# A change to a kernel

A Trainium2 kernel in Tile for eight cores. Each change is traced through the code before it is run; then its result is given, and at the end why.

## The inputs

From the reference program:

~~~python
kernel_name = 'mk_conv_preact_d1_conv_nchw384_r2_6287c4'
_drawn_inputs = setup_float32
def setup_float32(seed: int=0):
    np.random.seed(seed)
    _w = jnp.asarray
    def _rec_inputs():
        import jax
        import jax.numpy as jnp
        _gk = jax.random.key(0)
        x = -0.0001538 + 1 * jax.random.normal(jax.random.fold_in(_gk, 1), (16, 192, 32, 32), jnp.float32)
        return x
    x = _rec_inputs()
    def _L0_conv_setup():
        import jax, jax.numpy as jnp
        import numpy as np
        DIM = 192
        DIM_HEAD = 32
        NUM_HEAD = DIM // DIM_HEAD
        SCALE = DIM_HEAD ** (-0.5)
        key = jax.random.key(0)
        k1, k2, k3, k4 = jax.random.split(key, 4)
        x = jax.random.normal(k1, (16, DIM, 32, 32), dtype=jnp.float32)
        qkv_w = jax.random.normal(k2, (3 * DIM, DIM), dtype=jnp.float32) * DIM ** (-0.5)
        proj_w = jax.random.normal(k3, (DIM, DIM), dtype=jnp.float32) * DIM ** (-0.5)
        proj_b = jax.random.normal(k4, (DIM,), dtype=jnp.float32) * 0.01
        return {'x': x, 'qkv_w': qkv_w, 'proj_w': proj_w, 'proj_b': proj_b}
    _L0_conv_all = _L0_conv_setup()
    _L0_conv_in = {k: v for k, v in _L0_conv_all.items() if k in ('qkv_w', 'proj_w', 'proj_b')}
    del _L0_conv_all
    return {'x': x, 'L0_conv_qkv_w': _L0_conv_in['qkv_w'], 'L0_conv_proj_w': _L0_conv_in['proj_w'], 'L0_conv_proj_b': _L0_conv_in['proj_b']}
def setup_float32(seed=0):
    import zlib
    import numpy as np
    out = dict(_drawn_inputs(seed))
    spreads = {}
    factors = {'L0_conv_proj_b': 6.007}
    for name, (base, spread) in spreads.items():
        noise = np.random.default_rng([zlib.crc32(name.encode()), seed]).standard_normal(out[name].shape)
        drawn = base * np.exp(spread * noise) if base else spread * noise
        out[name] = jnp.asarray(drawn.astype(out[name].dtype))
    for name, factor in factors.items():
        out[name] = (out[name] * factor).astype(out[name].dtype)
    return out
def setup_inputs():
    return {k: jnp.asarray(v).astype(jnp.bfloat16) for k, v in setup_float32(0).items()}
~~~

## The kernel

This version passes the check below.

~~~python
import numpy as np
import ml_dtypes
from concourse import mybir
from concourse.libnrt import PhysicalAddress, get_dma_mask_from_physical, logical_to_physical_core_id
BF16 = mybir.dt.bfloat16
F32 = mybir.dt.float32
ACT = mybir.ActivationFunctionType
ALU = mybir.AluOpType
AX = mybir.AxisListType
ENG = mybir.EngineType
NB = 2
H = 96
N = 1024
QC = 256
KB = 8
NG = 8
SINGLE = 43
PAIRED = ((1, 3, 5, 7),) + ((3, 5, 7),) * 4 + ((1, 5, 7),) * 2 + ((3, 5),)
UNPAIRED = tuple(tuple(k for k in range(8) if k not in p and k + 1 not in p) for p in PAIRED)
ND = tuple(3 * (len(p) + len(u)) for p, u in zip(PAIRED, UNPAIRED))
SCALE = 32 ** -0.5
EPS = 1e-5
def input_shard_spec():
    return {"x": (("core_a", "core_b", "hbm"), None, None, None)}
def _constants():
    bf = np.zeros((128, 128 + 96), np.float32)
    bf[:, 0:128] = np.eye(128)
    for j in range(3):
        bf[:, 128 + 42 * j:128 + 42 * j + (10, 10, 12)[j]] = 1.0
    g = np.zeros((128, 2 * 96 + 32), np.float32)
    for p in range(128):
        for c in range(192):
            if c // 6 == p // 4:
                g[p, c] = 1.0 / 6.0
    g[96:128, 192:224] = np.eye(32)
    return np.concatenate([bf.astype(ml_dtypes.bfloat16), g.view(ml_dtypes.bfloat16)], axis=1)
def kernel(tc, ins, outs):
    nc = tc.nc
    x, wqkv, wp, pb = (ins["x"], ins["L0_conv_qkv_w"], ins["L0_conv_proj_w"], ins["L0_conv_proj_b"])
    out = outs[0]
    cst_d = nc.inline_tensor(_constants(), name="cst")
    xv = x.rearrange("b (h p) a w -> b p h (a w)", h=2)
    outv = out.rearrange("(r b) (h p) a w -> b h p r (a w)", b=2, h=2)
    with (
        tc.sbuf_pool(name="const", bufs=1) as cp,
        tc.sbuf_pool(name="big", bufs=1) as bp,
        tc.sbuf_pool(name="work", bufs=2) as wk,
        tc.sbuf_pool(name="ptp", bufs=8) as ptp,
        tc.sbuf_pool(name="psp", bufs=4) as psp,
        tc.psum_pool(name="sps", bufs=2) as sps,
        tc.psum_pool(name="odps", bufs=1) as odps,
        tc.psum_pool(name="otps", bufs=1) as otps,
    ):
        recv = [bp.tile([H, 8, 512], BF16, name=f"recv{g}") for g in range(NG)]
        with tc.collective(
            replica_groups=[list(range(8))], shared_outs=[r[:] for r in recv], sems=NG
        ) as cc:
          with tc.manual_schedule():
            xt = [bp.tile([H, 2, N], BF16, name=f"x{b}") for b in range(NB)]
            wn = cp.tile([H, 6, 192], BF16, name="wn")
            wpn = cp.tile([H, 2, 192], BF16, name="wpn")
            cst = cp.tile([128, 224 + 448], BF16, name="cst_s")
            cbf = cst[:, 0:224]
            cg = cst[:, 224:672].bitcast(F32)
            pbt = cp.tile([H, 2], BF16, name="pbt")
            xs = [bp.tile([128, 1536], BF16, name=f"xs{b}") for b in range(NB)]
            epst = cp.tile([H, 1], F32, name="epst")
            nc.gpsimd.memset(epst[:], EPS)
            zero = cp.tile([128, 512], BF16, name="zero")
            nc.vector.memset(zero[:], 0.0)
            nc.scalar.preload_act_table_set("natural_log_exp_and_others")
            xsv = x.rearrange("b c a w -> b (c a w)").rearrange("b (p f) -> b p f", p=128)
            nc.sync.dma_start(out=xs[0][:], in_=xsv[0])
            nc.scalar.dma_start(out=cst[:], in_=cst_d[:, :])
            nc.sync.dma_start(out=wn[:].rearrange("p k c -> p (k c)"), in_=wqkv.rearrange("(p k) c -> p (k c)", p=H))
            nc.sync.dma_start(out=xt[0][:], in_=xv[0])
            nc.sync.dma_start(out=wpn[:].rearrange("p k c -> p (k c)"), in_=wp.rearrange("(p k) c -> p (k c)", p=H))
            nc.sync.dma_start(out=xs[1][:], in_=xsv[1])
            nc.sync.dma_start(out=xt[1][:], in_=xv[1])
            nc.sync.dma_start(out=pbt[:], in_=pb.rearrange("(k p) -> p k", p=H))
            ident = cbf[:H, 0:96]
            wt = cp.tile([128, 2, 576], BF16, name="wt")
            nc.gpsimd.memset(wt[H:128], 0.0)
            wpt = cp.tile([H, 2, 192], BF16, name="wpt")
            xn = [bp.tile([128, 2, N], BF16, name=f"xn{b}") for b in range(NB)]
            for b in range(NB):
                nc.gpsimd.memset(xn[b][H:128], 0.0)
            gstat = [bp.tile([128, 2, 2], F32, name=f"gs{b}") for b in range(NB)]
            bst = [bp.tile([128, 3, 6], F32, name=f"bst{b}") for b in range(NB)]
            def gn_stats(b, c):
                nc.vector.bn_stats(out=bst[b][:, c, :], in_=xs[b][:, c * 512:(c + 1) * 512])
            def gn_aggr(b, n):
                m = gstat[b][:, 0, :]
                nc.vector.bn_aggr(out=m, in_=bst[b][:, 0:n])
                nc.vector.scalar_tensor_tensor(out=m[:, 1:2], in0=m[:, 0:1], scalar=m[:, 0:1], in1=m[:, 1:2],
                                               op0=ALU.mult, op1=ALU.add)
            def gn_sums_act(b):
                junk = wk.tile([128, 2, 512], BF16, name="gnjunk", bufs=1)
                m = gstat[b][:, 1, :]
                nc.scalar.activation(out=junk[:, 0], in_=xs[b][:, 1024:1536], func=ACT.Copy, scale=1.0 / 1024, accum_out=m[:, 0:1])
                nc.scalar.activation(out=junk[:, 1], in_=xs[b][:, 1024:1536], func=ACT.Square, scale=1.0 / 32, accum_out=m[:, 1:2])
            def gn_coeffs(b):
                ps = otps.tile([H, 2, 2, 2], F32, name="oth")
                n = 2 if b == 0 else 1
                for hh in range(2):
                    nc.tensor.matmul(out=ps[:, hh, 0:n, :].rearrange("p n k -> p (n k)"), lhsT=cg[:, hh * 96:hh * 96 + 96],
                                     rhs=gstat[b][:, 0:n, :].rearrange("p n k -> p (n k)"), start=True, stop=True)
                gm = wk.tile([H, 2, 2], F32, name="gm")
                if n == 2:
                    nc.vector.tensor_reduce(out=gm[:], in_=ps[:].rearrange("p h n k -> p h k n"), axis=AX.X, op=ALU.add)
                else:
                    nc.vector.tensor_scalar(out=gm[:], in0=ps[:, :, 0, :], scalar1=1.5, scalar2=None, op0=ALU.mult)
                var = wk.tile([H, 2], F32, name="gnvar")
                for hh in range(2):
                    nc.vector.scalar_tensor_tensor(out=var[:, hh:hh + 1], in0=gm[:, hh, 0:1], scalar=gm[:, hh, 0:1],
                                                   in1=gm[:, hh, 1:2], op0=ALU.mult, op1=ALU.subtract)
                rs = wk.tile([H, 2], F32, name="gnrs")
                nc.vector.tensor_scalar(out=var[:], in0=var[:], scalar1=-1.0, scalar2=0.0, op0=ALU.mult, op1=ALU.max)
                if b == 0:
                    lg = wk.tile([H, 2], F32, name="gnln")
                    nc.scalar.activation(out=lg[:], in_=var[:], func=ACT.Ln, bias=epst[:, 0:1])
                    nc.scalar.activation(out=rs[:], in_=lg[:], func=ACT.Exp, scale=-0.5)
                else:
                    half = wk.tile([H, 2], F32, name="gnhalf")
                    nc.gpsimd.memset(half[:], -0.5)
                    nc.gpsimd.tensor_scalar(out=var[:], in0=var[:], scalar1=EPS, scalar2=None, op0=ALU.add)
                    nc.gpsimd.tensor_tensor(out=rs[:], in0=var[:], in1=half[:], op=ALU.pow)
                nb = wk.tile([H, 2], F32, name="gnnb")
                if b == 0:
                    nc.vector.scalar_tensor_tensor(out=nb[:], in0=gm[:, :, 0], scalar=-1.0, in1=rs[:], op0=ALU.mult, op1=ALU.mult)
                else:
                    nc.gpsimd.tensor_tensor(out=nb[:], in0=gm[:, :, 0], in1=rs[:], op=ALU.mult)
                    nc.gpsimd.tensor_scalar(out=nb[:], in0=nb[:], scalar1=-1.0, scalar2=None, op0=ALU.mult)
                return rs, nb
            def gn_apply(eng, b, hh, rs, nb, c0, c1):
                eng.tensor_scalar(out=xn[b][0:H, hh, c0:c1], in0=xt[b][:, hh, c0:c1],
                                  scalar1=rs[:, hh:hh + 1], scalar2=nb[:, hh:hh + 1], op0=ALU.mult, op1=ALU.add)
            kt = [[bp.tile([H, 2, QC], BF16, name=f"kt{b}_{c}") for c in range(4)] for b in range(NB)]
            qt = [[bp.tile([H, 2, QC], BF16, name=f"qt{b}_{c}") for c in range(4)] for b in range(NB)]
            vt = [[bp.tile([128, 2, 192], BF16, name=f"vt{b}_{c}") for c in range(4)] for b in range(NB)]
            def qk_mm(ps, b, c, w0):
                for hh in range(2):
                    for ch in range(2):
                        nc.tensor.matmul(out=ps[:, hh * QC:(hh + 1) * QC],
                                         lhsT=wt[:, ch, w0 + hh * 96:w0 + hh * 96 + 96],
                                         rhs=xn[b][:, ch, c * QC:(c + 1) * QC], start=ch == 0, stop=ch == 1)
            def k_item(b, c):
                ps = otps.tile([H, 512], F32, name="oth")
                qk_mm(ps, b, c, 192)
                nc.vector.tensor_copy(out=kt[b][c][:].rearrange("p h q -> p (h q)"), in_=ps[:])
            def q_item(b, c):
                ps = otps.tile([H, 512], F32, name="oth")
                qk_mm(ps, b, c, 0)
                nc.vector.tensor_copy(out=qt[b][c][:].rearrange("p h q -> p (h q)"), in_=ps[:])
            def v_item(b, pr):
                ps = otps.tile([128, 2, 256], F32, name="oth")
                for k in range(2):
                    t0 = (pr * 2 + k) * 128
                    for ch in range(2):
                        nc.tensor.matmul(out=ps[:, k, 0:192], lhsT=xn[b][:, ch, t0:t0 + 128],
                                         rhs=wt[:, ch, 384:576], start=ch == 0, stop=ch == 1)
                nc.vector.tensor_copy(out=vt[b][pr][:], in_=ps[:, :, 0:192])
            def unit(u):
                return u // 32, (u // 8) % 4, u % 8
            s_tiles, p_tiles, ps_tiles, od_tiles, at_tiles = {}, {}, {}, {}, {}
            def qk(u):
                b, c, kb = unit(u)
                st = sps.tile([128, 3, 2, QC], F32, name="sps")
                s_tiles[u] = st
                for hh in range(2):
                    for j in range(3):
                        nc.tensor.matmul(out=st[:, j, hh, :],
                                         lhsT=kt[b][kb // 2][32 * j:32 * j + 32, hh, (kb % 2) * 128:(kb % 2) * 128 + 128],
                                         rhs=qt[b][c][32 * j:32 * j + 32, hh, :], start=True, stop=True)
            def expo(u):
                pt = ptp.tile([128, 3, 2, QC], BF16, name="pt")
                p_tiles[u] = pt
                nc.scalar.activation(out=pt[:].rearrange("p a b c -> p (a b c)"),
                                     in_=s_tiles[u][:].rearrange("p a b c -> p (a b c)"), func=ACT.Exp, scale=SCALE)
            def pair_add(u):
                t = psp.tile([128, 3, 512], BF16, name="psum2")
                ps_tiles[u] = t
                nc.vector.tensor_tensor(out=t[:].rearrange("p a b -> p (a b)"),
                                        in0=p_tiles[u - 1][:].rearrange("p a b c -> p (a b c)"),
                                        in1=p_tiles[u][:].rearrange("p a b c -> p (a b c)"), op=ALU.add)
            dq = []
            dcount = {}
            def av(u):
                b, c, kb = unit(u)
                g = u // 8
                if kb == 0:
                    od_tiles[g] = odps.tile([128, 512], F32, name="od")
                    dcount[g] = 0
                od = od_tiles[g]
                v = vt[b][kb // 2]
                def d_one():
                    if dq:
                        src, j = dq.pop(0)
                        nc.tensor.matmul(out=od[96:128, :], lhsT=cbf[:, 128 + 32 * j:160 + 32 * j], rhs=src(j),
                                         start=dcount[g] == 0, stop=dcount[g] == ND[g] - 1, skip_group_check=True,
                                         tile_position=(0, 96))
                        dcount[g] += 1
                if kb in UNPAIRED[g]:
                    dq.extend((lambda j: p_tiles[u][:, j].rearrange("p a b -> p (a b)"), j) for j in range(3))
                elif kb in PAIRED[g]:
                    dq.extend((lambda j: ps_tiles[u][:, j, :], j) for j in range(3))
                for hh in range(2):
                    d_one()
                    for j in range(3):
                        h = hh * 3 + j
                        nc.tensor.matmul(out=od[32 * j:32 * j + 32, hh * QC:(hh + 1) * QC],
                                         lhsT=v[:, kb % 2, 32 * h:32 * h + 32],
                                         rhs=p_tiles[u][:, j, hh, :], start=(kb == 0 and hh == 0),
                                         stop=(kb == 7), skip_group_check=True, tile_position=(0, 32 * j))
                while kb == 7 and dq:
                    d_one()
            ods_tiles, rt_tiles, rb_tiles = {}, {}, {}
            def od_copy(g):
                t = wk.tile([128, 512], F32, name="ods")
                ods_tiles[g] = t
                nc.vector.tensor_copy(out=t[:], in_=od_tiles[g][:])
            def recip(g):
                tp = otps.tile([128, 4, 32], F32, name="oth")
                for k in range(4):
                    nc.tensor.transpose(out=tp[:, k, :], in_=ods_tiles[g][96:128, k * 128:(k + 1) * 128],
                                        identity=cg[96:128, 192:224])
                rt = wk.tile([128, 4, 3], BF16, name="rt")
                with nc.allow_low_precision(reason="bf16 softmax denominators"):
                    nc.vector.reciprocal(out=rt[:], in_=tp[:, :, 0:30:10])
                re = wk.tile([128, 4, 3, 32], BF16, name="re")
                nc.vector.tensor_copy(out=re[:], in_=rt[:].unsqueeze(3).broadcast_to([128, 4, 3, 32]))
                rt_tiles[g] = re
            def norm(g):
                rb = otps.tile([H, 512], F32, name="oth")
                rt = rt_tiles[g]
                for k in range(4):
                    nc.tensor.matmul(out=rb[:, k * 128:(k + 1) * 128],
                                     lhsT=rt[:, k].rearrange("p a b -> p (a b)"),
                                     rhs=cbf[:, 0:128], start=True, stop=True)
                at = wk.tile([H, 2, QC], BF16, name="at", bufs=3)
                at_tiles[g] = at
                nc.vector.tensor_tensor(out=at[:].rearrange("p h q -> p (h q)"), in0=ods_tiles[g][0:96, :], in1=rb[:], op=ALU.mult)
            def proj(g):
                b, c = g // 4, g % 4
                ps = otps.tile([H, 2, QC], F32, name="oth")
                for oh in range(2):
                    for ih in range(2):
                        nc.tensor.matmul(out=ps[:, oh, :], lhsT=wpt[:, ih, oh * 96:oh * 96 + 96],
                                         rhs=at_tiles[g][:, ih, :], start=ih == 0, stop=ih == 1)
                y = bp.tile([H, 2, QC], BF16, name=f"y{g}")
                for oh in range(2):
                    nc.vector.scalar_tensor_tensor(out=y[:, oh, :], in0=ps[:, oh, :], scalar=pbt[:, oh:oh + 1],
                                                   in1=xt[b][:, oh, c * QC:(c + 1) * QC], op0=ALU.add, op1=ALU.add)
                return y
            def send(g, y):
                b, c = g // 4, g % 4
                yf = y[:].rearrange("p h q -> p (h q)")
                for arm in tc.SwitchCoreId([ENG.Pool, ENG.SP], n=128):
                    base = arm.logical - arm.logical % 8
                    r = arm.logical % 8
                    if r:
                        dst = PhysicalAddress.from_phys(logical_to_physical_core_id(base))
                        cc.remote_dma(recv[g][:, r, :], yf, remote_sem=cc.sems[g], pid=dst.pnc, routing_id=dst.rid,
                                      dma_engine_mask=get_dma_mask_from_physical(arm.pa.phys, dst.phys))
                    else:
                        inc = sum(get_dma_mask_from_physical(logical_to_physical_core_id(base + k), arm.pa.phys).bit_count()
                                  for k in range(1, 8))
                        if g == 0:
                            cc.wait_entry_barrier(synchronizes=[recv[0][:]])
                        for h in range(2):
                            nc.sync.dma_start(out=outv[b, h, :, 0, c * QC:(c + 1) * QC], in_=y[:, h, :])
                        cc.wait_inc(cc.sems[g], inc, acquire=[recv[g][:]])
                        rv = recv[g][:].rearrange("p r (h q) -> p r h q", h=2)
                        for h in range(2):
                            nc.sync.dma_start(out=outv[b, h, :, 1:8, c * QC:(c + 1) * QC], in_=rv[:, 1:8, h, :])
            def copy_w(eng, ch, c0, c1, tp):
                n = (c1 - c0) // 6
                eng(out=wt[0:H, ch, c0:c1].rearrange("c (p k) -> c p k", k=6),
                    in_=tp[:, ch, 0:576].rearrange("c (k p) -> c p k", k=6)[:, c0 // 6:c1 // 6, :])
            def warm(n):
                for _ in range(n):
                    nc.tensor.matmul(out=wps[:], lhsT=zero[:, 0:128], rhs=zero[:], start=True, stop=True)
            wps = odps.tile([128, 512], F32, name="od")
            warm(9)
            tp = sps.tile([H, 3, 1024], BF16, name="sps")
            gn_stats(0, 0)
            gn_sums_act(0)
            gn_stats(0, 1)
            gn_aggr(0, 2)
            for ch in range(2):
                for k in range(6):
                    nc.tensor.transpose(out=tp[:, ch, k * 96:(k + 1) * 96], in_=wn[:, k, ch * 96:(ch + 1) * 96],
                                        identity=ident)
            for ch in range(2):
                copy_w(nc.scalar.copy, ch, 0, 384, tp)
            rs, nb = gn_coeffs(0)
            warm(7)
            gn_apply(nc.vector, 0, 0, rs, nb, 0, 256)
            nc.scalar.activation(out=xn[0][0:H, 1, 0:256], in_=xt[0][:, 1, 0:256], func=ACT.Identity, scale=rs[:, 1:2], bias=nb[:, 1:2])
            for ch in range(2):
                copy_w(nc.scalar.copy, ch, 384, 576, tp)
            pk = [sps.tile([H, 512], F32, name="sps") for _ in range(2)]
            qk_mm(pk[0], 0, 0, 192)
            qk_mm(pk[1], 0, 0, 0)
            warm(3)
            nc.scalar.copy(out=kt[0][0][:].rearrange("p h q -> p (h q)"), in_=pk[0][:])
            gn_apply(nc.vector, 0, 0, rs, nb, 256, 512)
            gn_apply(nc.vector, 0, 1, rs, nb, 256, 512)
            nc.vector.tensor_copy(out=qt[0][0][:, 0, :], in_=pk[1][:, 0:256])
            nc.scalar.copy(out=qt[0][0][:, 1, :], in_=pk[1][:, 256:512])
            for hh in range(2):
                gn_apply(nc.vector, 0, hh, rs, nb, 512, 1024)
            def wp_item():
                tp2 = otps.tile([H, 2, 192], BF16, name="oth")
                for k in range(2):
                    for ch in range(2):
                        nc.tensor.transpose(out=tp2[:, ch, k * 96:(k + 1) * 96], in_=wpn[:, k, ch * 96:(ch + 1) * 96],
                                            identity=ident)
                for ch in range(2):
                    nc.vector.tensor_copy(out=wpt[:, ch, :].rearrange("c (p k) -> c p k", k=2),
                                          in_=tp2[:, ch, :].rearrange("c (k p) -> c p k", k=2))
            items = {}
            def at_period(i, f, *a):
                items.setdefault(i, []).append((f, a))
            for i, it in ((0, (k_item, 0, 1)), (1, (v_item, 0, 0)), (2, (k_item, 0, 2)), (3, (k_item, 0, 3)),
                          (4, (v_item, 0, 1)), (5, (q_item, 0, 1)), (6, (v_item, 0, 2)), (7, (wp_item,)),
                          (8, (v_item, 0, 3)), (10, (q_item, 0, 2)), (15, (q_item, 0, 3))):
                at_period(i, *it)
            for k in range(3):
                at_period(5 + k, gn_stats, 1, k)
            at_period(8, gn_aggr, 1, 3)
            for i in (1, 2):
                at_period(i, warm, 2)
            co = {}
            def coeffs1():
                co[1] = gn_coeffs(1)
            def apply1(hh):
                gn_apply(nc.gpsimd, 1, hh, co[1][0], co[1][1], 0, N)
            at_period(9, coeffs1)
            at_period(9, apply1, 0)
            at_period(9, apply1, 1)
            for i, it in ((16, (k_item, 1, 0)), (17, (q_item, 1, 0)), (18, (k_item, 1, 1)), (23, (k_item, 1, 2)),
                          (24, (k_item, 1, 3)), (25, (v_item, 1, 0)), (26, (v_item, 1, 1)),
                          (31, (v_item, 1, 2)), (32, (q_item, 1, 1)), (33, (v_item, 1, 3)), (41, (q_item, 1, 2)), (47, (q_item, 1, 3))):
                at_period(i, *it)
            NU = NG * 8
            avs = {i: [i - 3] for i in range(3, SINGLE)}
            avs.update({i: [i - 4, i - 3] for i in range(SINGLE + 1, NU - 1, 2)})
            avs.update({NU - 1: [NU - 4], NU: [NU - 3, NU - 2], NU + 1: [NU - 1]})
            qk(0)
            for i in range(NU + 2):
                if i + 1 < NU:
                    qk(i + 1)
                if i < NU:
                    expo(i)
                early = i < SINGLE
                g = i // 8 - 1
                if 8 <= i < NU and i % 8 == 3 + early:
                    recip(g)
                if early and i % 8 == 3:
                    for f, a in items.pop(i, []):
                        f(*a)
                if 8 <= i < NU and not early and i % 8 == 5:
                    send(g, proj(g))
                for u in avs.get(i, []):
                    av(u)
                    if u % 8 == 7:
                        od_copy(u // 8)
                if 8 <= i < NU and i % 8 == 4 + early:
                    norm(g)
                if early and 8 <= i and i % 8 == 6:
                    send(g, proj(g))
                for f, a in items.pop(i, []):
                    f(*a)
                if 0 < i <= NU and (i - 1) % 8 in PAIRED[(i - 1) // 8]:
                    pair_add(i - 1)
            recip(NG - 1)
            norm(NG - 1)
            send(NG - 1, proj(NG - 1))
~~~

## The check

Each version is built for the chip and then run in the instruction-level simulator with its race detector on. The run must end, and the outputs must be finite and agree with the reference within bounds. A version can fail by a data race, a semaphore race, a deadlock, NaN or inf, wrong values, a read of memory that it has not written, or a refusal by the build. The simulator fills memory that was never written with NaN and refuses most reads of bytes that still belong to an earlier tile. Tile gives a tile its slot at its first write; tiles of one tag take their slots in the order in which the code first writes them, while other ready work may be reordered; a deadlock over slots is found when the kernel is built. The race detector takes semaphore waits and drains, with what follows from them, as order. Queue order serves between TensorE's matmuls and transposes, except in the row-tile case below; on another engine it does not order a compute instruction's write after an earlier compute instruction's read, whatever the distance. It also counts as data races, when nothing orders them, two engines on one PSUM bank and 32-partition quadrant, reads included; two matmuls from different row tiles of one tiling mode into one bank and quadrant; and two Pool instructions in which different Q7 cores both read or both write the same 16 partitions, the cores being counted from each operand's start partition. A wait on an engine's compute instruction covers its earlier compute instructions. Most reads of SBUF or PSUM bytes last written under another tensor's name are refused, padding included.

## Change 1, to the kernel above

~~~diff
--- before.py
+++ after.py
@@ -1,6 +1,6 @@
 import numpy as np
 import ml_dtypes
-from concourse import mybir
+from concourse import bass, mybir
 from concourse.libnrt import PhysicalAddress, get_dma_mask_from_physical, logical_to_physical_core_id
 BF16 = mybir.dt.bfloat16
 F32 = mybir.dt.float32
@@ -20,6 +20,7 @@
 ND = tuple(3 * (len(p) + len(u)) for p, u in zip(PAIRED, UNPAIRED))
 SCALE = 32 ** -0.5
 EPS = 1e-5
+LIMIT = 78.0
 def input_shard_spec():
     return {"x": (("core_a", "core_b", "hbm"), None, None, None)}
 def _constants():
@@ -65,6 +66,12 @@
             pbt = cp.tile([H, 2], BF16, name="pbt")
             xs = [bp.tile([128, 1536], BF16, name=f"xs{b}") for b in range(NB)]
             epst = cp.tile([H, 1], F32, name="epst")
+            ones = cp.tile([H, 128], F32, name="ones")
+            mask = cp.tile([H, 3], F32, name="mask")
+            nc.gpsimd.memset(ones[:], 1.0)
+            nc.gpsimd.memset(mask[:], 0.0)
+            for j in range(3):
+                nc.gpsimd.memset(mask[32 * j:32 * j + 32, j:j + 1], 1.0)
             nc.gpsimd.memset(epst[:], EPS)
             zero = cp.tile([128, 512], BF16, name="zero")
             nc.vector.memset(zero[:], 0.0)
@@ -135,31 +142,70 @@
             def gn_apply(eng, b, hh, rs, nb, c0, c1):
                 eng.tensor_scalar(out=xn[b][0:H, hh, c0:c1], in0=xt[b][:, hh, c0:c1],
                                   scalar1=rs[:, hh:hh + 1], scalar2=nb[:, hh:hh + 1], op0=ALU.mult, op1=ALU.add)
-            kt = [[bp.tile([H, 2, QC], BF16, name=f"kt{b}_{c}") for c in range(4)] for b in range(NB)]
-            qt = [[bp.tile([H, 2, QC], BF16, name=f"qt{b}_{c}") for c in range(4)] for b in range(NB)]
-            vt = [[bp.tile([128, 2, 192], BF16, name=f"vt{b}_{c}") for c in range(4)] for b in range(NB)]
+            kta = bp.tile([H, NB, 2, N], BF16, name="kta")
+            qta = bp.tile([H, NB, 2, N], BF16, name="qta")
+            vta = bp.tile([128, NB, 2, KB, 96], BF16, name="vta")
+            ata = bp.tile([H, 2, NB, 2, N], BF16, name="ata")
+            kmax = bp.tile([H, NB, 4], F32, name="kmax")
+            qmax = bp.tile([H, NB, 4], F32, name="qmax")
+            scales = bp.tile([128, 10], F32, name="scales")
             def qk_mm(ps, b, c, w0):
                 for hh in range(2):
                     for ch in range(2):
                         nc.tensor.matmul(out=ps[:, hh * QC:(hh + 1) * QC],
                                          lhsT=wt[:, ch, w0 + hh * 96:w0 + hh * 96 + 96],
                                          rhs=xn[b][:, ch, c * QC:(c + 1) * QC], start=ch == 0, stop=ch == 1)
+            def absmax_dve(src, mx, b, c):
+                nc.vector.tensor_reduce(out=mx[:, b, c:c + 1], in_=src, axis=AX.X, op=ALU.max, apply_absolute_value=True)
+            def absmax(dst, mx, b, c):
+                v = dst[:, b, :, c * QC:(c + 1) * QC]
+                if b == 0 and mx is kmax:
+                    nc.vector.tensor_reduce(out=mx[:, b, c:c + 1], in_=v, axis=AX.XY, op=ALU.max, apply_absolute_value=True)
+                    return
+                t = wk.tile([H, 512], F32, name="amax")
+                nc.gpsimd.tensor_tensor(out=t[:, 0:256], in0=v[:, 0], in1=v[:, 1], op=ALU.abs_max)
+                o, n = 0, 128
+                while n:
+                    last = n == 1
+                    nc.gpsimd.tensor_tensor(out=mx[:, b, c:c + 1] if last else t[:, o + 2 * n:o + 3 * n],
+                                            in0=t[:, o:o + n], in1=t[:, o + n:o + 2 * n], op=ALU.max)
+                    o, n = o + 2 * n, n // 2
             def k_item(b, c):
                 ps = otps.tile([H, 512], F32, name="oth")
                 qk_mm(ps, b, c, 192)
-                nc.vector.tensor_copy(out=kt[b][c][:].rearrange("p h q -> p (h q)"), in_=ps[:])
+                nc.vector.tensor_copy(out=kta[:, b, :, c * QC:(c + 1) * QC], in_=ps[:].rearrange("p (h q) -> p h q", h=2))
+                absmax(kta, kmax, b, c)
             def q_item(b, c):
                 ps = otps.tile([H, 512], F32, name="oth")
                 qk_mm(ps, b, c, 0)
-                nc.vector.tensor_copy(out=qt[b][c][:].rearrange("p h q -> p (h q)"), in_=ps[:])
-            def v_item(b, pr):
+                nc.vector.tensor_copy(out=qta[:, b, :, c * QC:(c + 1) * QC], in_=ps[:].rearrange("p (h q) -> p h q", h=2))
+                absmax(qta, qmax, b, c)
+            def bound_mm(ps, b, c, k0, k1):
+                n = k1 - k0
+                prod = wk.tile([H, 3, n], F32, name=f"prod{n}")
+                nc.vector.scalar_tensor_tensor(out=prod[:], in0=mask[:].unsqueeze(2).broadcast_to([H, 3, n]),
+                                               scalar=qmax[:, b, c:c + 1],
+                                               in1=kmax[:, b, k0:k1].unsqueeze(1).broadcast_to([H, 3, n]),
+                                               op0=ALU.mult, op1=ALU.mult)
+                nc.tensor.matmul(out=ps, lhsT=ones[:], rhs=prod[:].rearrange("p a b -> p (a b)"), start=True, stop=True)
+            def bound_scale(ps, col):
+                mx = wk.tile([128, 1], F32, name="bmax")
+                nc.vector.tensor_reduce(out=mx[:], in_=ps, axis=AX.X, op=ALU.max)
+                nc.vector.tensor_scalar(out=scales[:, col:col + 1], in0=mx[:], scalar1=LIMIT / SCALE, scalar2=SCALE,
+                                        op0=ALU.is_lt, op1=ALU.mult)
+            def v_item(b, pr, *bounds):
                 ps = otps.tile([128, 2, 256], F32, name="oth")
                 for k in range(2):
                     t0 = (pr * 2 + k) * 128
                     for ch in range(2):
                         nc.tensor.matmul(out=ps[:, k, 0:192], lhsT=xn[b][:, ch, t0:t0 + 128],
                                          rhs=wt[:, ch, 384:576], start=ch == 0, stop=ch == 1)
-                nc.vector.tensor_copy(out=vt[b][pr][:], in_=ps[:, :, 0:192])
+                for col, c, k0, k1 in bounds:
+                    bound_mm(ps[:, 0, 192:192 + 3 * (k1 - k0)], b, c, k0, k1)
+                nc.vector.tensor_copy(out=vta[:, b, :, 2 * pr:2 * pr + 2, :].rearrange("p h k c -> p k h c"),
+                                      in_=ps[:, :, 0:192].rearrange("p k (h c) -> p k h c", h=2))
+                for col, c, k0, k1 in bounds:
+                    bound_scale(ps[:, 0, 192:192 + 3 * (k1 - k0)], col)
             def unit(u):
                 return u // 32, (u // 8) % 4, u % 8
             s_tiles, p_tiles, ps_tiles, od_tiles, at_tiles = {}, {}, {}, {}, {}
@@ -170,13 +216,15 @@
                 for hh in range(2):
                     for j in range(3):
                         nc.tensor.matmul(out=st[:, j, hh, :],
-                                         lhsT=kt[b][kb // 2][32 * j:32 * j + 32, hh, (kb % 2) * 128:(kb % 2) * 128 + 128],
-                                         rhs=qt[b][c][32 * j:32 * j + 32, hh, :], start=True, stop=True)
+                                         lhsT=kta[32 * j:32 * j + 32, b, hh, kb * 128:kb * 128 + 128],
+                                         rhs=qta[32 * j:32 * j + 32, b, hh, c * QC:(c + 1) * QC], start=True, stop=True)
             def expo(u):
                 pt = ptp.tile([128, 3, 2, QC], BF16, name="pt")
                 p_tiles[u] = pt
+                b, c, kb = unit(u)
+                col = min(kb // 2, 2) if u < 8 else 2 + c if b == 0 else 6 + c
                 nc.scalar.activation(out=pt[:].rearrange("p a b c -> p (a b c)"),
-                                     in_=s_tiles[u][:].rearrange("p a b c -> p (a b c)"), func=ACT.Exp, scale=SCALE)
+                                     in_=s_tiles[u][:].rearrange("p a b c -> p (a b c)"), func=ACT.Exp, scale=scales[:, col:col + 1])
             def pair_add(u):
                 t = psp.tile([128, 3, 512], BF16, name="psum2")
                 ps_tiles[u] = t
@@ -192,7 +240,6 @@
                     od_tiles[g] = odps.tile([128, 512], F32, name="od")
                     dcount[g] = 0
                 od = od_tiles[g]
-                v = vt[b][kb // 2]
                 def d_one():
                     if dq:
                         src, j = dq.pop(0)
@@ -207,9 +254,8 @@
                 for hh in range(2):
                     d_one()
                     for j in range(3):
-                        h = hh * 3 + j
                         nc.tensor.matmul(out=od[32 * j:32 * j + 32, hh * QC:(hh + 1) * QC],
-                                         lhsT=v[:, kb % 2, 32 * h:32 * h + 32],
+                                         lhsT=vta[:, b, hh, kb, 32 * j:32 * j + 32],
                                          rhs=p_tiles[u][:, j, hh, :], start=(kb == 0 and hh == 0),
                                          stop=(kb == 7), skip_group_check=True, tile_position=(0, 32 * j))
                 while kb == 7 and dq:
@@ -219,8 +265,9 @@
                 t = wk.tile([128, 512], F32, name="ods")
                 ods_tiles[g] = t
                 nc.vector.tensor_copy(out=t[:], in_=od_tiles[g][:])
-            def recip(g):
-                tp = otps.tile([128, 4, 32], F32, name="oth")
+            def recip(g, bounds=()):
+                tpb = otps.tile([128, 512], F32, name="oth")
+                tp = tpb[:, 0:128].rearrange("p (k d) -> p k d", k=4)
                 for k in range(4):
                     nc.tensor.transpose(out=tp[:, k, :], in_=ods_tiles[g][96:128, k * 128:(k + 1) * 128],
                                         identity=cg[96:128, 192:224])
@@ -230,6 +277,9 @@
                 re = wk.tile([128, 4, 3, 32], BF16, name="re")
                 nc.vector.tensor_copy(out=re[:], in_=rt[:].unsqueeze(3).broadcast_to([128, 4, 3, 32]))
                 rt_tiles[g] = re
+                for n, (b, c, col) in enumerate(bounds):
+                    bound_mm(tpb[:, 128 + 16 * n:140 + 16 * n], b, c, 0, 4)
+                    bound_scale(tpb[:, 128 + 16 * n:140 + 16 * n], col)
             def norm(g):
                 rb = otps.tile([H, 512], F32, name="oth")
                 rt = rt_tiles[g]
@@ -237,16 +287,17 @@
                     nc.tensor.matmul(out=rb[:, k * 128:(k + 1) * 128],
                                      lhsT=rt[:, k].rearrange("p a b -> p (a b)"),
                                      rhs=cbf[:, 0:128], start=True, stop=True)
-                at = wk.tile([H, 2, QC], BF16, name="at", bufs=3)
-                at_tiles[g] = at
-                nc.vector.tensor_tensor(out=at[:].rearrange("p h q -> p (h q)"), in0=ods_tiles[g][0:96, :], in1=rb[:], op=ALU.mult)
-            def proj(g):
+                b, c = g // 4, g % 4
+                nc.vector.tensor_tensor(out=ata[:, 0, b, :, c * QC:(c + 1) * QC],
+                                        in0=ods_tiles[g][0:96, :].rearrange("p (h q) -> p h q", h=2),
+                                        in1=rb[:].rearrange("p (h q) -> p h q", h=2), op=ALU.mult)
+            def proj(g, slot):
                 b, c = g // 4, g % 4
                 ps = otps.tile([H, 2, QC], F32, name="oth")
                 for oh in range(2):
                     for ih in range(2):
                         nc.tensor.matmul(out=ps[:, oh, :], lhsT=wpt[:, ih, oh * 96:oh * 96 + 96],
-                                         rhs=at_tiles[g][:, ih, :], start=ih == 0, stop=ih == 1)
+                                         rhs=ata[:, bass.ds(slot, 1), b, ih, c * QC:(c + 1) * QC], start=ih == 0, stop=ih == 1)
                 y = bp.tile([H, 2, QC], BF16, name=f"y{g}")
                 for oh in range(2):
                     nc.vector.scalar_tensor_tensor(out=y[:, oh, :], in0=ps[:, oh, :], scalar=pbt[:, oh:oh + 1],
@@ -299,17 +350,25 @@
             nc.scalar.activation(out=xn[0][0:H, 1, 0:256], in_=xt[0][:, 1, 0:256], func=ACT.Identity, scale=rs[:, 1:2], bias=nb[:, 1:2])
             for ch in range(2):
                 copy_w(nc.scalar.copy, ch, 384, 576, tp)
+            gn_apply(nc.vector, 0, 0, rs, nb, 256, 512)
+            gn_apply(nc.vector, 0, 1, rs, nb, 256, 512)
             pk = [sps.tile([H, 512], F32, name="sps") for _ in range(2)]
             qk_mm(pk[0], 0, 0, 192)
+            nc.scalar.copy(out=kta[:, 0, :, 0:QC], in_=pk[0][:].rearrange("p (h q) -> p h q", h=2))
+            absmax_dve(pk[0][:], kmax, 0, 0)
             qk_mm(pk[1], 0, 0, 0)
-            warm(3)
-            nc.scalar.copy(out=kt[0][0][:].rearrange("p h q -> p (h q)"), in_=pk[0][:])
-            gn_apply(nc.vector, 0, 0, rs, nb, 256, 512)
-            gn_apply(nc.vector, 0, 1, rs, nb, 256, 512)
-            nc.vector.tensor_copy(out=qt[0][0][:, 0, :], in_=pk[1][:, 0:256])
-            nc.scalar.copy(out=qt[0][0][:, 1, :], in_=pk[1][:, 256:512])
-            for hh in range(2):
-                gn_apply(nc.vector, 0, hh, rs, nb, 512, 1024)
+            nc.scalar.copy(out=qta[:, 0, :, 0:QC], in_=pk[1][:].rearrange("p (h q) -> p h q", h=2))
+            absmax_dve(pk[1][:], qmax, 0, 0)
+            pk1 = otps.tile([H, 512], F32, name="oth")
+            qk_mm(pk1, 0, 1, 192)
+            nc.scalar.copy(out=kta[:, 0, :, QC:2 * QC], in_=pk1[:].rearrange("p (h q) -> p h q", h=2))
+            warm(2)
+            bound_mm(wps[:, 0:3], 0, 0, 0, 1)
+            absmax_dve(pk1[:], kmax, 0, 1)
+            bound_scale(wps[:, 0:3], 0)
+            nc.scalar.activation(out=xn[0][0:H, 1, 512:1024], in_=xt[0][:, 1, 512:1024], func=ACT.Identity,
+                                 scale=rs[:, 1:2], bias=nb[:, 1:2])
+            gn_apply(nc.vector, 0, 0, rs, nb, 512, 1024)
             def wp_item():
                 tp2 = otps.tile([H, 2, 192], BF16, name="oth")
                 for k in range(2):
@@ -322,9 +381,9 @@
             items = {}
             def at_period(i, f, *a):
                 items.setdefault(i, []).append((f, a))
-            for i, it in ((0, (k_item, 0, 1)), (1, (v_item, 0, 0)), (2, (k_item, 0, 2)), (3, (k_item, 0, 3)),
-                          (4, (v_item, 0, 1)), (5, (q_item, 0, 1)), (6, (v_item, 0, 2)), (7, (wp_item,)),
-                          (8, (v_item, 0, 3)), (10, (q_item, 0, 2)), (15, (q_item, 0, 3))):
+            for i, it in ((0, (v_item, 0, 0, (1, 0, 1, 2))), (1, (k_item, 0, 2)), (2, (k_item, 0, 3)),
+                          (3, (v_item, 0, 1, (2, 0, 2, 4))), (4, (q_item, 0, 1)), (5, (v_item, 0, 2)),
+                          (6, (v_item, 0, 3, (3, 1, 0, 4))), (7, (wp_item,)), (10, (q_item, 0, 2)), (15, (q_item, 0, 3))):
                 at_period(i, *it)
             for k in range(3):
                 at_period(5 + k, gn_stats, 1, k)
@@ -340,9 +399,55 @@
             at_period(9, apply1, 0)
             at_period(9, apply1, 1)
             for i, it in ((16, (k_item, 1, 0)), (17, (q_item, 1, 0)), (18, (k_item, 1, 1)), (23, (k_item, 1, 2)),
-                          (24, (k_item, 1, 3)), (25, (v_item, 1, 0)), (26, (v_item, 1, 1)),
-                          (31, (v_item, 1, 2)), (32, (q_item, 1, 1)), (33, (v_item, 1, 3)), (41, (q_item, 1, 2)), (47, (q_item, 1, 3))):
+                          (24, (k_item, 1, 3)), (25, (v_item, 1, 0)), (26, (v_item, 1, 1, (6, 0, 0, 4))),
+                          (31, (v_item, 1, 2)), (32, (q_item, 1, 1)), (33, (v_item, 1, 3)), (34, (q_item, 1, 2)),
+                          (39, (q_item, 1, 3))):
                 at_period(i, *it)
+            bounds = {12: [(0, 2, 4)], 20: [(0, 3, 5)], 36: [(1, 1, 7), (1, 2, 8)], 43: [(1, 3, 9)]}
+            projs = {47: 0, 49: 1, 53: 5, 54: 2, 55: 3, 57: 4, 61: 6}
+            flag = cp.tile([1, 1], mybir.dt.int32, name="flag")
+            def fallback():
+                qf = qta[:].rearrange("p b h n -> p (b h n)")
+                kf = kta[:].rearrange("p b h n -> p (b h n)")
+                vf = vta[:].rearrange("p b h k c -> p (b h k c)")
+                af = ata[:, 1].rearrange("p b h n -> p (b h n)")
+                with tc.For_i(0, 2 * NB, 1) as bh, tc.For_i(0, KB, 1) as qb:
+                    q0 = bh * N + qb * 128
+                    fq = cp.tile([H, 128], BF16, name="fq")
+                    fk = cp.tile([H, N], BF16, name="fk")
+                    fv = cp.tile([128, KB * 96], BF16, name="fv")
+                    nc.vector.tensor_copy(out=fq[:], in_=qf[:, bass.ds(q0, 128)])
+                    nc.vector.tensor_copy(out=fk[:], in_=kf[:, bass.ds(bh * N, N)])
+                    nc.vector.tensor_copy(out=fv[:], in_=vf[:, bass.ds(bh * (KB * 96), KB * 96)])
+                    fp = cp.tile([128, N], BF16, name="fp")
+                    fx = cp.tile([128, N], BF16, name="fx")
+                    oo = otps.tile([H, 512], F32, name="oth")
+                    st = sps.tile([128, 3, 512], F32, name="sps")
+                    for j in range(3):
+                        r = slice(32 * j, 32 * j + 32)
+                        for k in range(2):
+                            nc.tensor.matmul(out=st[:, k, :], lhsT=fq[r, :],
+                                             rhs=fk[r, k * 512:(k + 1) * 512], start=True, stop=True)
+                        sv = st[:, 0:2, :].rearrange("p a b -> p (a b)")
+                        nm = wk.tile([128, 1], F32, name="fnm")
+                        nc.vector.tensor_reduce(out=nm[:], in_=sv, axis=AX.X, op=ALU.max)
+                        nc.vector.tensor_scalar(out=nm[:], in0=nm[:], scalar1=-SCALE, scalar2=None, op0=ALU.mult)
+                        den = wk.tile([128, 1], F32, name="fden")
+                        pv = fp[:]
+                        nc.scalar.activation(out=pv, in_=sv, func=ACT.Exp, scale=SCALE, bias=nm[:, 0:1], accum_out=den[:, 0:1])
+                        nc.vector.reciprocal(out=den[:], in_=den[:])
+                        nc.vector.tensor_scalar(out=pv, in0=pv, scalar1=den[:, 0:1], scalar2=None, op0=ALU.mult)
+                        tb = st[:, 2, :].bitcast(BF16)
+                        for k in range(KB):
+                            nc.tensor.transpose(out=tb[:, k * 128:(k + 1) * 128], in_=pv[:, k * 128:(k + 1) * 128],
+                                                identity=cbf[:, 0:128])
+                        pxv = fx[:]
+                        nc.vector.tensor_copy(out=pxv, in_=tb)
+                        for k in range(KB):
+                            nc.tensor.matmul(out=oo[r, 0:128], lhsT=fv[:, k * 96 + 32 * j:k * 96 + 32 * j + 32],
+                                             rhs=pxv[:, k * 128:(k + 1) * 128], start=k == 0, stop=k == KB - 1,
+                                             skip_group_check=True, tile_position=(0, 32 * j))
+                    nc.vector.tensor_copy(out=af[:, bass.ds(q0, 128)], in_=oo[:, 0:128])
             NU = NG * 8
             avs = {i: [i - 3] for i in range(3, SINGLE)}
             avs.update({i: [i - 4, i - 3] for i in range(SINGLE + 1, NU - 1, 2)})
@@ -354,26 +459,32 @@
                 if i < NU:
                     expo(i)
                 early = i < SINGLE
+                if i == 45:
+                    low = wk.tile([1, 1], F32, name="low")
+                    nc.vector.tensor_reduce(out=low[:], in_=scales[0:1, :], axis=AX.X, op=ALU.min)
+                    nc.vector.tensor_scalar(out=flag[:], in0=low[:], scalar1=SCALE / 2, scalar2=None, op0=ALU.is_lt)
+                if i == 46:
+                    slot = nc.values_load(flag[0:1, 0:1], min_val=0, max_val=1)
+                    with tc.If(slot > 0, preferred_fallthrough_block=False):
+                        fallback()
                 g = i // 8 - 1
                 if 8 <= i < NU and i % 8 == 3 + early:
-                    recip(g)
+                    recip(g, bounds.get(i, ()))
                 if early and i % 8 == 3:
                     for f, a in items.pop(i, []):
                         f(*a)
-                if 8 <= i < NU and not early and i % 8 == 5:
-                    send(g, proj(g))
+                if i in projs:
+                    send(projs[i], proj(projs[i], slot))
                 for u in avs.get(i, []):
                     av(u)
                     if u % 8 == 7:
                         od_copy(u // 8)
                 if 8 <= i < NU and i % 8 == 4 + early:
                     norm(g)
-                if early and 8 <= i and i % 8 == 6:
-                    send(g, proj(g))
                 for f, a in items.pop(i, []):
                     f(*a)
                 if 0 < i <= NU and (i - 1) % 8 in PAIRED[(i - 1) // 8]:
                     pair_add(i - 1)
             recip(NG - 1)
             norm(NG - 1)
-            send(NG - 1, proj(NG - 1))
+            send(NG - 1, proj(NG - 1, slot))
~~~

### Trace

1. The diff in order.
- Import `bass`; constant `LIMIT = 78.0`.
- New const tiles `ones` [96,128] F32 and `mask` [96,3] F32, with five Pool memsets before that of `epst`.
- `kt`/`qt`/`vt` lists become `kta`, `qta`, `vta`. New: `ata`, `kmax`, `qmax`, `scales`.
- `absmax_dve`, `absmax` (Pool tree, tag `amax`), `bound_mm` (tags `prod{n}`), `bound_scale` (tag `bmax`); `v_item` takes bounds in columns 192 up of its bank.
- `qk`, `av` read the merged tiles; `expo` takes a `scales` column as its scale.
- `recip` widens its `oth` tile and takes bounds; `norm` writes slot 0 of `ata`; `proj` reads `ata` at a register slot.
- The preamble is reordered, with `pk1` in tag `oth` and a bound in `wps`.
- Schedule tables change; `fallback` is added under `tc.If` at i=46; sends start at i=47.

2. Are all `scales` columns written before use? Column 0 comes from the preamble, 1 at i=0, 2 at i=3, 3 at i=6, 4 at i=12, 5 at i=20, 6 at i=26, 7 and 8 at i=36, 9 at i=43. `recip` fires at 12, 20, 36 (`i % 8 == 3 + early`, early true) and at 43 (early false, 43 % 8 = 3), so every key of `bounds` is used. First uses by `expo`: columns 0, 1, 2 at i=0, 2, 4; columns 3, 4, 5 at 8, 16, 24; columns 6, 7, 8, 9 at 32, 40, 48, 56. Each follows its write. The `low` reduction at i=45 finds all ten written.

3. Are `kmax` and `qmax` written before each bound? Batch 0: k chunks 0 and 1 in the preamble, 2 and 3 at i=1 and 2; q chunks 0 preamble, 1 at 4, 2 at 10, 3 at 15. Batch 1: k at 16, 18, 23, 24; q at 17, 32, 34, 39. The bounds at 0, 3, 6, 12, 20, 26, 36, 43 all come later than their inputs.

4. Do `qk` and `av` find their data? `qk(2)` runs at i=1 and needs chunk 1, done in the preamble; `qk(4)` at i=3 needs chunk 2 from i=1; `qk(6)` at i=5 needs chunk 3 from i=2. `qk(40)` at 39 needs q chunk 1 from 32; `qk(56)` at 55 needs chunk 3 from 39. `av(6)` at i=9 needs v pair 3 from i=6; `av(38)` at i=41 needs it from 33.

5. The tree in `absmax`: offsets o run 0, 256, 384, 448, 480, 496, 504, 508 for n = 128 down to 1. The n=2 trip writes 508:510 and the last reads 508 and 509. It stays inside 512 columns, with no output over its own input. All operands start at partition 0, so cores agree.

6. Does a bound disturb a neighbour in its bank? In `v_item`, both accumulation groups are complete before `bound_mm` uses `start=True`. The Trainium skill's PSUM page says that such a matmul clears written-bits and leaves other data, so columns 0:192 survive to their copy. In `recip` the reciprocal reads before the bound matmul, and same-bank accesses of two engines in one tile are serialized. No failure.

7. Is the scale ever 0 on these inputs? q and k are near unit variance; with 512 values per row and chunk the maxima are near 3.2, so a bound is about 32 × 3.2 × 3.2 ≈ 330, against 78 / SCALE ≈ 441. `slot` is most likely 0, and the unwritten half of `ata` is not read. Were a bound exceeded, `fallback` fills every column of slot 1: 4 × 8 trips of 128.

8. Does the fallback's `sps` tile block `qk(48)`? Slots hold units 46 and 47; `expo(46)` precedes the If and frees one. The fallback tile takes it and releases it at its end, so `qk(48)` takes it without needing `expo(47)`. Sends begin with g=0 at 47, keeping the entry barrier first; `norm(5)` at 52 and `norm(6)` at 60 precede projections at 53 and 61. SBUF grows by roughly 25 KiB from about 171, below 208.

9. Pool memsets. The neighbours are:
`nc.gpsimd.memset(mask[:], 0.0)`
`nc.gpsimd.memset(mask[32 * j:32 * j + 32, j:j + 1], 1.0)`
`nc.gpsimd.memset(epst[:], EPS)`.
The check counts cores from the operand's start partition. `ones[:]`, `mask[:]` and `epst[:]` start at 0, so core 2 writes partitions 32-47, core 3 48-63, core 4 64-79, core 5 80-95. For j=1 the start is 32: core 0 writes 32-47 and core 1 48-63. For j=2 the start is 64: cores 0 and 1 write 64-95. Only j=0 agrees with the full memsets.

10. Does something order these? `mask[:]` and the column memsets overlap in bytes, so a dependency gives j=1 and j=2 a wait on it. That would also cover `ones`. The next instruction, `epst[:]`, is another tile: it overlaps neither and reads nothing, so no data dependency calls for a wait on j=1 or j=2. Queue order does not serve: the Trainium skill's GPSIMD page says that a core starts the next instruction as soon as its own share is done, while others may still write. If nothing orders them, core 2 may thus write `epst` in 32-47 while core 0 still writes `mask` there.

11. Does the difference of bytes close it? The check names different cores that both write the same 16 partitions, and puts two reads on the same footing; it asks for no shared byte. The older Pool code never meets the case: its memsets from partition 96 touch 96-127 alone, and everything else starts at 0. So, if nothing orders it, the pair j=1 or j=2 against `epst[:]` fits the rule as worded, on every core's run.

12. Smaller risk: `rhs=ata[:, bass.ds(slot, 1), b, ih, ...]` has shape [96,1,256] against an output of [96,256]; element counts agree, and nothing printed shows a refusal.

13. Weighing: schedule, slots, bounds and space close. The Pool memsets with shifted cores, likely unordered, come first in the program and need no particular data. The forecast is a data race there, with doubt over whether the detector requires shared bytes.

Verdict before the run: it fails with a data race (chance of passing: 41 in 100).

### Result

The version was refused by the build.

~~~text
AssertionError: tensor_tensor on nc.gpsimd: abs_max with in0 dt.bfloat16, in1 dt.bfloat16 and out dt.float32 has no Pool-engine datapath: with a floating-point out the Pool engine runs only pow, or add, subtract and mult on floating-point inputs (neuron-cc: NCC_IBIR766 "the Pool engine only supports pow/add/subtract/mult for float TensorTensor", or NCC_IXCG966 / NCC_IXCG083 when in0 is a 32- or 64-bit integer); use nc.vector.tensor_tensor
~~~

## Trying a fix

The message refuses `op=ALU.abs_max` on `nc.gpsimd` with two bf16 inputs and a float32 output: with a floating-point output, Pool runs only pow, add, subtract and mult. That is the first line of the tree in `absmax`, first reached by `(q_item, 0, 1)` at period 4, since `k_item` of batch 0 returns earlier through the vector reduction. The tree's `op=ALU.max` lines break the same rule. A repair needs the per-row absolute maximum on an engine that has it; the branch already used for `kmax` computes just that from the same view, so it serves all chunks. Steps 9 and 10 suspect another Pool fault: the `mask` memsets from partitions 32 and 64 meet `epst[:]` on other cores, perhaps unordered. Writing `mask` on the vector engine removes that pair as well.

~~~diff
--- before.py
+++ after.py
@@ -70,7 +70,7 @@
             mask = cp.tile([H, 3], F32, name="mask")
             nc.gpsimd.memset(ones[:], 1.0)
-            nc.gpsimd.memset(mask[:], 0.0)
+            nc.vector.memset(mask[:], 0.0)
             for j in range(3):
-                nc.gpsimd.memset(mask[32 * j:32 * j + 32, j:j + 1], 1.0)
+                nc.vector.memset(mask[32 * j:32 * j + 32, j:j + 1], 1.0)
             nc.gpsimd.memset(epst[:], EPS)
             zero = cp.tile([128, 512], BF16, name="zero")
@@ -160,15 +160,5 @@
             def absmax(dst, mx, b, c):
                 v = dst[:, b, :, c * QC:(c + 1) * QC]
-                if b == 0 and mx is kmax:
-                    nc.vector.tensor_reduce(out=mx[:, b, c:c + 1], in_=v, axis=AX.XY, op=ALU.max, apply_absolute_value=True)
-                    return
-                t = wk.tile([H, 512], F32, name="amax")
-                nc.gpsimd.tensor_tensor(out=t[:, 0:256], in0=v[:, 0], in1=v[:, 1], op=ALU.abs_max)
-                o, n = 0, 128
-                while n:
-                    last = n == 1
-                    nc.gpsimd.tensor_tensor(out=mx[:, b, c:c + 1] if last else t[:, o + 2 * n:o + 3 * n],
-                                            in0=t[:, o:o + n], in1=t[:, o + n:o + 2 * n], op=ALU.max)
-                    o, n = o + 2 * n, n // 2
+                nc.vector.tensor_reduce(out=mx[:, b, c:c + 1], in_=v, axis=AX.XY, op=ALU.max, apply_absolute_value=True)
             def k_item(b, c):
                 ps = otps.tile([H, 512], F32, name="oth")
~~~

No abs_max or max is left on Pool, and the reduction form was already accepted for two batch 0 chunks before the refusal. The `amax` tiles go, so space shrinks. All remaining Pool operands over partitions 0 to 95 start at 0. Later code was never built: the register slot in `proj`, with its extra dimension of one, the load of `flag`, and the loops under `tc.If` could each bring a second refusal. That leaves passing a little likelier than not. Chance of passing: 60 in 100.

The patched version passed the check.

The run confirms that the build accepts the kernel without `abs_max` and `max` on Pool, and that the outputs agree; the patched version was not run on a chip. The patch cures the fault. It gives up computing these maxima on Pool beside VectorE's work. The `mask` hunk was not tested alone, so "unordered" for those memsets is not proven. Register slot, `flag` load and loops all built.

## Why change 1 failed

The rule comes from the build: Pool's `tensor_tensor` accepts only a short list of operations when its output is floating point, and maxima are not on it. Before the change the kernel used `nc.gpsimd.tensor_tensor` only with `ALU.pow` and `ALU.mult`, both on that list. The build stopped at the first line of the tree, so the `ALU.max` lines below it were never reached.

On a chip. The build refuses this version, so no program exists and nothing reaches a chip.

The trace in hindsight. Step 5 missed the fault. What it says of the `absmax` tree's offsets, overlap and start partitions holds, but it never asked whether `abs_max` and `max` are operations that Pool's `tensor_tensor` has; they were assumed legal on Pool. The older Pool `tensor_tensor` calls use only `pow` and `mult`, so these were new operations for that engine and needed their own check. The printed code could raise the question, but the answer is a rule of the build.

Steps 9 to 11, and the forecast in step 13, rest on the memsets of `mask` against that of `epst`. The forecast was false: the build refused the version, so no race was reported. The patched version moves the `mask` memsets to VectorE together with the other mend, so its pass does not show that they had to move. The hazard of two cores on the same partitions stays real on trn2; whether something ordered these memsets, or the detector would have counted them, is not settled by what is printed.

Step 3 is correct: each bound comes later than its inputs.

To carry over. When a change adds an elementwise instruction on Pool with a float output, check the operation itself against the ones that engine runs (pow, add, subtract, mult for `tensor_tensor`), as well as its shapes and partitions.
